# A change to a kernel

A Trainium2 kernel in raw Bass. Each change is traced through the code before it is run; then its result is given, and at the end why.

## The inputs

The reference program's inputs, by name, type and shape:

~~~text
L0_attn_x: float32 [4, 2048, 256]
L0_attn_norm_w: float32 [256]
L0_attn_norm_b: float32 [256]
L0_attn_W_in: float32 [256, 512]
L0_attn_W_gate: float32 [256, 512]
L0_attn_W_dt: float32 [512, 512]
L0_attn_b_dt: float32 [512]
L0_attn_W_B: float32 [512, 16]
L0_attn_W_C: float32 [512, 16]
L0_attn_A_log: float32 [512, 16]
L0_attn_W_out: float32 [512, 256]
L0_ffn_Wr: float32 [8, 256]
L0_ffn_W1: float32 [8, 256, 1024]
L0_ffn_b1: float32 [8, 1024]
L0_ffn_W2: float32 [8, 1024, 256]
L0_ffn_b2: float32 [8, 256]
L0_c: float32 [4, 256]
L0_wmod: float32 [256, 1536]
L1_attn_Wq: float32 [256, 256]
L1_attn_Wk: float32 [256, 256]
L1_attn_Wv: float32 [256, 256]
L1_attn_Wbeta: float32 [256, 16]
L1_attn_b_beta: float32 [16]
L1_attn_Wo: float32 [256, 256]
L1_attn_b_o: float32 [256]
L1_attn_ln_g: float32 [256]
L1_attn_ln_b: float32 [256]
L1_ffn_v_first: float32 [4, 512, 256]
L1_ffn_capital_shares: float32 [3]
L1_ffn_ln1_w: float32 [256]
L1_ffn_ln1_b: float32 [256]
L1_ffn_ln2_w: float32 [256]
L1_ffn_ln2_b: float32 [256]
L1_ffn_Wr: float32 [256, 256]
L1_ffn_Wv: float32 [256, 256]
L1_ffn_Wo: float32 [256, 256]
L1_ffn_Ws: float32 [256, 256]
L1_ffn_K_rwkv: float32 [2, 256, 1024]
L1_ffn_V_rwkv: float32 [2, 1024, 256]
L1_ffn_conf_rwkv: float32 [2, 256]
L1_ffn_W1: float32 [256, 256]
L1_ffn_W2: float32 [256, 256]
L1_ffn_W3: float32 [256, 256]
L1_ffn_conf_trans: float32 [256]
L1_ffn_w_diff: float32 [256]
L1_ffn_W_aff: float32 [256, 3]
L1_ffn_W_bridge: float32 [256, 256]
L1_c: float32 [4, 256]
L1_wmod: float32 [256, 1536]
~~~

## The kernel

This version passes the check below. Parts that the changes do not touch are left out, as marked.

~~~python
import math
from contextlib import ExitStack
import concourse.bass as bass
from concourse import mybir
F32 = mybir.dt.float32
F32R = mybir.dt.float32r
ALU = mybir.AluOpType
ACT = mybir.ActivationFunctionType
AX = mybir.AxisListType.X
P = 128
B, T, C = 4, 2048, 256
CT = 512
NT = CT // P
NCH = B * T // CT
CPB = T // CT
KC = C // P
# ... lines 17 to 20 left out
E_MOE = 8
EPS = 1e-5
# ... lines 23 to 65 left out
        self.t, self.full, self.free, self.uses, self.last = tensor, full, free, uses, last
    def fills_before(self, chunk, use):
        if use in self.last:
# ... lines 69 to 72 left out
class Signal:
    def __init__(self, sem, n, first=0):
        self.sem, self.n, self.first = sem, n, first
    def at(self, chunk, k):
        return (chunk - self.first) * self.n + k
class Lane:
    pass
class Own:
    def __init__(self, eng, sig, chunk):
        self.eng, self.sig, self.chunk, self.k = eng, sig, chunk, 0
    def mark(self, instruction):
        self.k += 1
        instruction.then_inc(self.sig.sem, 1)
        return self.k
    def wait(self, k=None):
        self.eng.wait_ge(self.sig.sem, self.sig.at(self.chunk, self.k if k is None else k))
    def step(self, instruction):
        self.mark(instruction)
        self.wait()
    def end(self):
        assert self.k == self.sig.n, f"{self.k} own steps, {self.sig.n} stated"
# ... lines 94 to 102 left out
    at = 0
# ... lines 104 to 110 left out
def since(eng, sig, chunk, k=0):
    if sig.at(chunk, k) > 0:
        eng.wait_ge(sig.sem, sig.at(chunk, k))
PACE = {
# ... lines 115 to 132 left out
    },
    "act": {
        "w_w_s_t": 25, "w_high0": 32, "w_high1": 40, "w_high2": 47, "w_high3": 51, "w_high4": 64, "w_high5": 83,
# ... lines 136 to 155 stand in the diff
    },
    "dve": {
        "w_rows": -27, "w_sums": 8, "w_columns": 90, "xnl0": 1, "xnl1": 3, "clip0": 20, "clip1": 20, "clip2":
        20, "clip3": 20, "a_stats": 98, "low0": 119, "low1": 120, "router": 121, "prob": 121, "ffn0": 145,
        "ffn1": 146, "x2": 158, "end_a_stats": 103, "end_low0": 110, "end_low1": 110, "end_router": 111,
# ... lines 161 to 203 left out
def build(nc, w, out):
    ctx = ExitStack()
    with ctx:
# ... lines 207 to 216 left out
        def over(name, shape, at, dt=F32, skip=0):
            where[name] = where[at] + skip
            return nc.alloc_sbuf_tensor_at(name, list(shape), dt, offset=where[name])
# ... lines 220 to 222 left out
        def signal(name, n, first=0):
            return Signal(sem(name), n, first)
# ... lines 225 to 241 left out
        modrow = [over("modrow0", [B, len(MADE[0]) * C], "z")]
        gate = sb("gate", [P, DB, CT])
        acc = sb("acc", [P, NT, DI])
        n0 = sb("n0", [P, NT, C])
        bcs = over("bcs", [2 * DS, CT], "hs", skip=4 * (DB - 1) * CT)
        yT = over("yT", [P, DB, CT], "hs", skip=4 * DB * CT)
        bb = sb("bb", [P, 2, CT])
        xb = [sb(f"xb{k}", [P, NT, C]) for k in range(NX)]
# ... lines 250 to 256 stand in the diff
        w_in_t = over("w_in_t", [P, DB, C], "f1h")
        w_s_t = over("w_s_t", [P, KC, C], "f1l")
        w_bc_in = over("w_bc_in", [P, DB, 2 * DS], "f1l", skip=4 * KC * C)
        w_s = over("w_s", [P, KC, C], "f1h")
        w_2 = over("w_2", [P, KC, C], "f1h", skip=4 * KC * C)
        hid = sb("hid", [P, NHB, CT])
        rows_f = over("rows_f", [8, CT], "hid", skip=4 * (NHB - 1) * CT)
# ... lines 264 to 305 left out
        mhalf = sb("mhalf", [P, NT])
# ... lines 307 to 323 left out
        st_f, mv_f, rs_f = sb("st_f", [P, NT, 6]), sb("mv_f", [P, NT, 2]), sb("rs_f", [P, NT])
        nm_f, nb_f = sb("nm_f", [P, NT]), sb("nb_f", [P, NT])
        carrier = sb("carrier", [P, 2])
        lg = sb("lg", [P, NT, E_MOE])
        lg_m = sb("lg_m", [P, NT])
# ... lines 329 to 333 left out
        psum = {name: ctx.enter_context(nc.psum_tensor(f"ps_{name}", [P, CT], F32))
# ... lines 335 to 339 left out
        def bank_at(chunk, use):
            return last_bank_of[use] if chunk == NCH - 1 and use in last_bank_of else bank_of[use]
# ... lines 342 to 346 left out
        def fill(eng, chunk, use):
            b = bank_at(chunk, use)
            if b.fills_before(chunk, use) > CREDIT:
                eng.wait_ge(b.free, b.fills_before(chunk, use))
            return b
        def take(eng, chunk, use):
            b = bank_at(chunk, use)
            eng.wait_ge(b.full, b.fills_with(chunk, use))
            return b
        def used(eng, chunk, use):
            b = bank_at(chunk, use)
            eng.wait_ge(b.free, b.fills_with(chunk, use))
# ... lines 359 to 387 left out
        s_state = signal("s_state", DS)
        s_wout = signal("s_wout", 16)
        s_wog = signal("s_wog", 1)
# ... lines 391 to 403 stand in the diff
        for X, tag, first in ((X_ALL, "", 0), (X_LAST, "_last", NCH - 1)):
# ... lines 405 to 414 stand in the diff
            X.x_bx = signal(f"x_bx{tag}", 2, first)
            X.x_sl = signal(f"x_sl{tag}", KC, first)
            X.x_xb = signal(f"x_xb{tag}", 1, first)
            X.x_x3 = signal(f"x_x3{tag}", 1, first)
            X.x_th = signal(f"x_th{tag}", 1, first)
            X.x_sg = signal(f"x_sg{tag}", 1, first)
            X.x_sq = signal(f"x_sq{tag}", 2 * NHB, first)
            X.x_hfree = signal(f"x_hfree{tag}", 2 * (NHB - 1), first)
# ... lines 423 to 516 left out
        def step_of(dve):
            def step(ins):
                done[0] += 1
                ins.then_inc(u_dve, 1)
                dve.wait_ge(u_dve, done[0])
# ... lines 522 to 581 left out
        with nc.Block() as block:
            @block.sync
            def _(sp):
                for semaphore in [x for b in bank.values() for x in (b.full, b.free)]:
# ... lines 586 to 588 left out
                for n in range(2):
                    for at, m, src in pieces[n]:
                        sp.dma_start(staged(n)[:, :, at:at + m], src).then_inc(u_stage[n], 16)
                for dst, src in ((cols[:, 0:2], col(w["L0_attn_norm_w"])), (cols[:, 2:4], col(w["L0_attn_norm_b"]))):
                    sp.dma_start(dst, src).then_inc(u_nw, 16)
                for dst, src in folded:
                    sp.dma_start(dst, src).then_inc(u_fold, 16)
                sp.dma_start(xb[0][:, :, :], x_v[0:1].rearrange("a p t m -> p (a t) m")).then_inc(s_xin.sem, 16)
                for dst, src in small:
                    sp.dma_start(dst, src).then_inc(u_load, 16)
# ... lines 599 to 680 left out
            def _(dve):
# ... lines 682 to 689 left out
                def split_w_in():
                    dve.wait_ge(u_stage[0], stage_filled(0))
                    dve.wait_ge(u_nw, 32)
                    for c in range(KC):
                        ins = scaled_split(w_in, c, staged(0)[:, c, :])
# ... lines 695 to 697 left out
                def split_w_dt():
                    for m in range(KC):
                        dve.wait_ge(u_prod, m + 1)
                        ins = scaled_split(w_dt, m, psum[("A1", "B3")[m]][:, :])
# ... lines 702 to 762 left out
        with nc.Block() as block:
            @block.sync
            def _(sp):
                def load_x(i, dst, sig):
                    sp.dma_start(dst[:, :, :], x_v[i:i + 1].rearrange("a p t m -> p (a t) m")).then_inc(sig.sem, 16)
# ... lines 768 to 778 left out
                def step(i, name, k):
                    if name == "unit":
                        s, d = k // DB, k % DB
                        if d == 0 and 1 <= s < DS - 1:
                            inputs_made(sp, i, s)
                            load_b(i, s + 1)
                        if (s, d) == (DS // 4, 1) and i % CPB == 0:
                            since_x1(sp, i)
                            sp.dma_start(w_out[:, :, :], kp(w["L0_attn_W_out"])).then_inc(s_wout.sem, 16)
# ... lines 788 to 819 left out
                def slot_out(j, name):
                    if j == 0:
                        sp.wait_ge(u_mods, 32)
                    sp.dma_start(ws_out[SLOTS.index(name) % 2][:, :, :], kp(w_down[name])).then_inc(s_wo[name].sem, 16)
# ... lines 824 to 842 left out
                def x_stream(j):
# ... lines 844 to 850 left out
                    for h, name in enumerate(("rv", "sw")):
# ... lines 852 to 855 left out
                        else:
                            take(sp, j, f"wo{h}")
                            take(sp, j, f"wo{1 - h}")
                            sp.dma_start(w_last[name][:, :, :, :].bitcast(F32).rearrange("p h k m -> p (h k m)"),
                                         w_split[SLOTS.index(name)]).then_inc(s_w_last[name].sem, 16)
# ... lines 861 to 885 left out
                def w_stream(_):
                    yield "fold"
                    for dst, src in ((w_s, w["L1_ffn_Ws"]), (w_2, w["L1_ffn_W2"])):
                        sp.dma_start(dst[:, :, :], kp(src)).then_inc(u_fold, 16)
                    for n in range(NSLOT + 1):
                        if n < NSLOT:
# ... lines 892 to 896 left out
                            for at, m, src in slots[n]:
                                sp.dma_start(wst[n % 2][:, :, at:at + m], src).then_inc(v_stage[n % 2], 16)
# ... lines 899 to 904 left out
                    sp.wait_ge(u_rows, 2)
                    sp.dma_start(mods[:, LAYER_ROWS[0] * C:], modrow[1][:, 0:LAYER_ROWS[1] * C]).then_inc(u_mods, 16)
                weave(PACE["sp"], step, n_stream, f_stream, x_stream, w_stream)
# ... lines 908 to 918 stand in the diff
                    if d == 0:
                        pool.wait_ge(s_bb[s % 2].sem, s_bb[s % 2].at(i, 16 * (s // 2 + 1)))
                    pool.tensor_tensor(bu[:, u % 4, :], z[:, d, :], bb[:, s % 2, :], ALU.mult)\
                        .then_inc((s_bu if s else s_bu0).sem, 1)
                def step(i, name, k):
                    if name == "unit" and DB <= k < DS * DB:
                        used(pool, i, f"dA{k - 4}")
                        input_of(i, k)
                    if (name, k) == ("unit", DS * DB // 2) and i % CPB == 0:
                        mod_ready(pool, "s", i)
                        pool.wait_ge(s_wout.sem, s_wout.at(i // CPB, 16))
                        pool.tensor_tensor(w_out[:, :, :], w_out[:, :, :], per_tile(m_row("gA0"), DB), ALU.mult)\
                            .then_inc(s_wog.sem, 1)
                def n_stream(i):
                    own = Own(pool, o_pool_n, i)
# ... lines 934 to 966 left out
                    pool.wait_ge(s_gx.sem, s_gx.at(i, 1))
                    pool.tensor_tensor(x[:, :, :], x[:, :, :], n0[:, :, :], ALU.add).then_inc(s_xg.sem, 1)
# ... lines 969 to 987 stand in the diff
                    mod_ready(pool, "e", j)
                    take(pool, j, "h2T0")
                    take(pool, j, "h2T1")
                    pool.tensor_tensor(X.hA[:, :, :], X.nE[:, :, :], per_tile(m_row("cA1")), ALU.mult)\
                        .then_inc(X.x_part.sem, 1)
                    pool.wait_ge(X.x_part.sem, X.x_part.at(j, 1))
                    pool.tensor_tensor(X.hA[:, :, :], X.hA[:, :, :], per_tile(m_row("sA1o")), ALU.add)\
# ... lines 995 to 1007 left out
                def w_stream(_):
                    for n in range(NSLOT):
                        yield f"low{n}"
                        pool.wait_ge(v_high, n + 1)
                        pool.tensor_tensor(wsp[n % 2][:, 1], wst[n % 2][:, :, :], wsp[n % 2][:, 0].bitcast(F32),
                                           ALU.subtract).then_inc(v_low, 1)
                weave(PACE["pool"], step, n_stream, f_stream, x_stream, w_stream)
            @block.scalar
            def _(act):
                def apply(dst, src, rs, nb, sig):
                    for t in range(NT):
                        ins = act.activation(dst[:, t, :], src[:, t, :], ACT.Identity, scale=rs[:, t:t + 1],
                                             bias=nb[:, t:t + 1])
                    ins.then_inc(sig.sem, 1)
                def n_stream(i):
                    x = xb[i % NX]
                    for n, (ready, at) in enumerate(((s_xin, 16), (s_h0, 1))):
# ... lines 1025 to 1028 left out
                        for t in range(NT):
                            ins = act.activation(n0[:, t, :], x[:, t, :], ACT.Identity, accum_out=sum_s[:, t:t + 1])
                        ins.then_inc(s_sum.sem, 1)
                        yield f"sq{n}"
                        act.wait_ge(s_nm.sem, s_nm.at(i, n + 1))
                        for t in range(NT):
                            ins = act.activation(n0[:, t, :], x[:, t, :], ACT.Square, bias=nm_s[:, t:t + 1],
                                                 accum_out=sq_s[:, t:t + 1])
                        ins.then_inc(s_sq.sem, 1)
# ... lines 1038 to 1040 left out
                    for c in range(KC):
                        yield f"xn{c}"
                        b = take(act, i, f"xn{c}")
                        act.activation(xnh[:, c, :], b.t[:, :], ACT.Copy).then_inc(s_xnh.sem, 1)
# ... lines 1045 to 1050 left out
                    act.activation(bcs[:, :], b.t[0:2 * DS, :], ACT.Identity, bias=in_col[0:2 * DS, 2 * DB:2 * DB + 1])\
                       .then_inc(b.free, 1)
                    for k in range(DB):
                        yield f"dt{k}"
                        b = take(act, i, f"dt{k}")
                        act.activation(dt[:, k, :], b.t[:, :], ACT.Exp, bias=bdt_col[:, k:k + 1]).then_inc(b.free, 1)
                    for k in range(DB):
# ... lines 1058 to 1061 left out
                        act.activation(gate[:, k, :], b.t[:, :], ACT.Silu, bias=in_col[:, DB + k:DB + k + 1])\
                           .then_inc(b.free, 1)
# ... lines 1064 to 1068 left out
                    act.activation(ctok[:, :, :], b.t[:, 0:NT * 2 * DS].rearrange("p (t c) -> p t c", t=NT),
                                   ACT.Copy).then_inc(b.free, 1)
                    for k in range(DB):
                        yield f"z{k}"
                        b = take(act, i, f"z{k}")
                        act.activation(z[:, k, :], b.t[:, :], ACT.Identity, bias=in_col[:, k:k + 1])\
                           .then_inc(b.free, 1)
                    for k in range(DB):
                        yield f"softplus{k}"
                        act.wait_ge(s_clip.sem, s_clip.at(i, k + 1))
                        act.activation(dt[:, k, :], dt[:, k, :], ACT.Ln, bias=1.0).then_inc(s_dt.sem, 1)
                def step(i, name, k):
                    if name == "unit":
                        s, d = k // DB, k % DB
                        if d == 2 and s >= 1:
                            for u in (s * DB - 2, s * DB - 1):
                                used(act, i, f"dA{u}")
                            act.activation(state[:, s - 1, :], hs[:, (s - 1) % 2, :, CT - 1], ACT.Copy)\
                               .then_inc(s_state.sem, 1)
                        if s < DS:
                            if s == 0:
                                act.wait_ge(s_dt.sem, s_dt.at(i, d + 1))
                            b = fill(act, i, f"dA{k}")
                            act.activation(b.t[:, :], dt[:, d, :], ACT.Exp, scale=a_neg[:, d, s:s + 1])\
                               .then_inc(b.full, 1)
                        if DB + 2 <= k < DB + 2 + NT:
                            t = k - DB - 2
                            b = take(act, i, f"hT{t}")
                            if t == 0:
                                used(act, i, "ct")
                                if i:
                                    take(act, i - 1, "y2")
                                    take(act, i - 1, "y3")
                            act.activation(acc[:, t, :], b.t[:, :], ACT.Copy, scale=ctok[:, t, 0:1])\
                               .then_inc(b.free, 1)
                def to_rows(j, use, rows):
                    b = take(act, j, use)
                    act.activation(rows[:, :], b.t[0:8, :], ACT.Copy).then_inc(b.free, 1)
                def f_stream(j):
                    yield "a_norm"
# ... lines 1109 to 1111 left out
                    act.wait_ge(f_rs.sem, f_rs.at(j, 1))
                    apply(nF, xb[j % NX], rs_f, nb_f, f_n)
                    for k in range(KC):
# ... lines 1115 to 1131 stand in the diff
                        b = take(act, j, f"c{k}")
                        hidden_free(act, j, "c", k)
                        act.activation(hid[:, k, :], b.t[:, :], ACT.Identity, bias=b1_col[:, k:k + 1])\
                           .then_inc(b.free, 1)
# ... lines 1136 to 1144 left out
                    for t in range(NT):
                        ins = act.activation(pb[:, t, :], m_row("gB0b"), ACT.Copy, scale=prob[:, t:t + 1])
                    ins.then_inc(f_pb.sem, 1)
                def turned(j, use, k, scale, shift):
                    X = lane_of(j)
                    b = take(act, j, f"{use}{k}")
                    act.activation(X.ff[:, k, :], b.t[:, :], ACT.Identity, scale=scale, bias=shift).then_inc(b.free, 1)
                def affine(n, k):
# ... lines 1153 to 1162 stand in the diff
                    if j == 0:
                        for k in range(2):
                            act.wait_ge(v_store[k], 16 * NSLOT // 2)
                    since(act, X.x_x5, j)
                    act.wait_ge(X.x_rs.sem, X.x_rs.at(j, 1))
                    apply(X.nE, xb[j % NX], X.rs_x, X.nb_x, X.x_n)
# ... lines 1169 to 1174 left out
                    act.activation(logit, logit, ACT.Tanh, scale=0.5).then_inc(X.x_th.sem, 1)
                    act.wait_ge(X.x_th.sem, X.x_th.at(j, 1))
                    act.activation(X.bx[:, :, :].rearrange("p t (h d) -> p t h d", h=NH),
                                   logit.unsqueeze(3).to_broadcast([P, NT, NH, HD]),
                                   ACT.Identity, scale=0.5, bias=0.5).then_inc(X.x_bx.sem, 1)
                    for k in range(KC):
                        yield f"kvT{k}"
                        b = take(act, j, f"kvT{k}")
                        act.activation(X.ca[:, k, :], b.t[:, :], ACT.Copy).then_inc(b.free, 1)
                    yield "q"
                    take(act, j, "kvT0")
                    take(act, j, "kvT1")
                    act.activation(X.qx[:, :, :].rearrange("p t (h d) -> p t h d", h=NH),
                                   X.sm[:, :, 0:NH].unsqueeze(3).to_broadcast([P, NT, NH, HD]),
                                   ACT.Copy).then_inc(X.x_bx.sem, 1)
                    yield "j_norm"
                    act.wait_ge(X.x_rs.sem, X.x_rs.at(j, 4))
# ... lines 1192 to 1201 stand in the diff
                        act.activation(X.cb[:, k, :], b.t[:, :], ACT.Tanh, scale=0.5).then_inc(b.free, 1)
                    for k in range(KC):
                        yield f"sW{k}"
                        b = take(act, j, f"sW{k}")
                        act.activation(X.ca[:, k, :], b.t[:, :], ACT.Tanh, scale=0.5).then_inc(b.free, 1)
                    yield "m_norm"
                    act.wait_ge(X.x_rs.sem, X.x_rs.at(j, 5))
# ... lines 1209 to 1218 stand in the diff
                    used(act, j, "bidsT")
                    act.activation(X.sg[:, :, :], X.bl[:, :, 0:4], ACT.Sigmoid).then_inc(X.x_sg.sem, 1)
                    for name in "op":
                        for k in range(NHB):
# ... lines 1223 to 1226 left out
                            act.activation(hid[:, k, :], b.t[:, :], ACT.Relu).then_inc(b.free, 1)
                            used(act, j, use)
                            act.activation(hid[:, k, :], hid[:, k, :], ACT.Square).then_inc(X.x_sq.sem, 1)
                def w_stream(_):
# ... lines 1231 to 1234 left out
                    for n in range(NSLOT):
# ... lines 1236 to 1239 left out
                        if n == SW:
                            act.wait_ge(u_prod, 4)
                            act.wait_ge(v_low, n - 1)
                            act.activation(wst[n % 2][:, :, 0:C], psum["B3"][:, :].rearrange("p (m c) -> p m c", m=KC),
                                           ACT.Copy).then_inc(v_sw, 1)
                            act.wait_ge(v_sw, 1)
                        act.activation(wsp[n % 2][:, 0], wst[n % 2][:, :, :], ACT.Copy).then_inc(v_high, 1)
# ... lines 1247 to 1263 stand in the diff
                                                          in1=scale, op0=ALU.subtract, op1=ALU.mult))
                def finish(dst, src, rs, shift, sig):
                    for t in range(NT):
                        ins = dve.scalar_tensor_tensor(out=dst[:, t, :], in0=src[:, t, :], scalar=rs[:, t:t + 1],
                                                       in1=shift(t), op0=ALU.mult, op1=ALU.add)
                    ins.then_inc(sig.sem, 1)
                def pair(b):
                    return b.t[:, :].rearrange("p (t c) -> p t c", t=2)
                def read_out(i, s, t):
# ... lines 1273 to 1275 left out
                    dve.scalar_tensor_tensor(out=acc[:, t, :], in0=b.t[:, :], scalar=ctok[:, t, s:s + 1],
                                             in1=acc[:, t, :], op0=ALU.mult, op1=ALU.add).then_inc(b.free, 1)
                def n_stream(i):
                    for c in range(KC):
# ... lines 1280 to 1282 left out
                        dve.tensor_tensor(xnl[:, c, :], b.t[:, :], xnh[:, c, :].bitcast(F32), ALU.subtract)\
                           .then_inc(b.free, 1)
# ... lines 1285 to 1289 left out
                def step(i, name, k):
                    if name == "unit":
                        s, d = k // DB, k % DB
                        if d == 0 and 2 <= s < DS:
                            dve.wait_ge(s_state.sem, s_state.at(i, s - 1))
                        if (s, d) == (2, 0):
                            take(dve, i, f"hT{NT - 2}")
                            take(dve, i, f"hT{NT - 1}")
                        if s < DS:
                            if s:
                                dve.wait_ge(s_bu.sem, s_bu.at(i, k + 1 - DB))
                            else:
                                dve.wait_ge(s_bu0.sem, s_bu0.at(i, k + 1))
                            if i % CPB:
                                dve.wait_ge(s_state.sem, s_state.at(i - 1, s + 1))
                            if k == DB - 1:
                                used(dve, i, "ct")
                            b = take(dve, i, f"dA{k}")
                            dve.tensor_tensor_scan(hs[:, s % 2, d, :], b.t[:, :], bu[:, k % 4, :],
                                                   state[:, s, d:d + 1] if i % CPB else 0.0, ALU.mult, ALU.add)\
                               .then_inc(b.free, 1)
                        if s >= 2:
                            read_out(i, s - 1, d)
                    if name == "y":
                        if k == 0:
                            dve.wait_ge(s_state.sem, s_state.at(i, DS))
                        used(dve, i, f"gt{k}")
                        b = take(dve, i, f"y{k}")
                        dve.tensor_tensor(yT[:, k, :], b.t[:, :], gate[:, k, :], ALU.mult).then_inc(b.free, 1)
                    if name == "out":
                        dve.wait_ge(s_xg.sem, s_xg.at(i, 1))
                        b = take(dve, i, f"wo{k}")
                        tiles = xb[i % NX][:, 2 * k:2 * k + 2, :]
                        dve.tensor_tensor(tiles, pair(b), tiles, ALU.add).then_inc(b.free, 1)
                def f_stream(j):
                    own = Own(dve, o_dve_f, j)
                    own_step = own.step
# ... lines 1327 to 1346 stand in the diff
                    own_step(dve.reciprocal(lg_m[:, :], lg_m[:, :]))
                    dve.tensor_tensor(prob[:, :], lg_m[:, :], lg[:, :, E_MOE - 1], ALU.mult).then_inc(f_prob.sem, 1)
                    for p in range(2):
# ... lines 1350 to 1353 left out
                        for t in (2 * p, 2 * p + 1):
                            ins = dve.scalar_tensor_tensor(out=nn1[:, t, :], in0=b.t[:, t % 2 * C:(t % 2 + 1) * C],
                                                           scalar=prob[:, t:t + 1], in1=m_row("gB0"),
                                                           op0=ALU.mult, op1=ALU.mult)
                        ins.then_inc(b.free, 1)
# ... lines 1359 to 1362 left out
                    dve.tensor_tensor(x1[:, :, :], x1[:, :, :], nn1[:, :, :], ALU.add).then_inc(f_x2.sem, 1)
                    own.end()
                def x_stream(j):
                    X = lane_of(j)
                    own = Own(dve, X.o_dve, j)
                    own_step = own.step
# ... lines 1369 to 1379 stand in the diff
                        own_step(dve.tensor_copy(X.sm[:, t, :], b.t[:, C:NQ]))
                        dve.tensor_tensor(X.nn[:, t, :].rearrange("p (h d) -> p h d", h=NH),
                                          b.t[:, 0:C].rearrange("p (h d) -> p h d", h=NH),
                                          X.sm[:, t, NH:2 * NH].unsqueeze(2).to_broadcast([P, NH, HD]), ALU.mult)\
                           .then_inc(b.free, 1)
                    yield "beta"
                    dve.tensor_tensor(X.sm[:, :, 2 * NH:3 * NH], X.sm[:, :, 2 * NH:3 * NH],
                                      bbeta_row[:, :].unsqueeze(1).to_broadcast([P, NT, NH]), ALU.add)\
                       .then_inc(X.x_sm.sem, 1)
                    for k in range(KC):
# ... lines 1390 to 1394 left out
                        dve.tensor_tensor_scan(X.cb[:, k, :], b.t[:, :], X.ca[:, k, :],
                                               state_l[:, k:k + 1] if j % CPB else 0.0, ALU.mult, ALU.add)\
                           .then_inc(b.free, 1)
                        used(dve, j, f"btT{k}")
                        dve.tensor_copy(state_l[:, k:k + 1], X.cb[:, k, CT - 1:CT]).then_inc(X.x_sl.sem, 1)
                        yield f"qs{k}"
                        b = take(dve, j, f"qsT{k}")
                        dve.tensor_tensor(X.ca[:, k, :], X.cb[:, k, :], b.t[:, :], ALU.mult).then_inc(b.free, 1)
                    for p in range(2):
                        yield f"ao{p}"
                        b = take(dve, j, f"ao{p}")
                        dve.wait_ge(X.x_h2.sem, X.x_h2.at(j, 1))
                        dve.tensor_tensor(X.hA[:, 2 * p:2 * p + 2, :], pair(b), X.hA[:, 2 * p:2 * p + 2, :], ALU.add)\
                           .then_inc(b.free, 1)
# ... lines 1409 to 1417 stand in the diff
                    dve.wait_ge(X.x_rs.sem, X.x_rs.at(j, 2))
# ... lines 1419 to 1434 stand in the diff
                    for k in range(KC):
                        yield f"v{k}"
                        b = take(dve, j, f"v{k}")
                        used(dve, j, f"r{k}")
                        dve.scalar_tensor_tensor(out=X.cb[:, k, :], in0=X.cb[:, k, :], scalar=1.0, in1=b.t[:, :],
                                                 op0=ALU.add, op1=ALU.mult).then_inc(b.free, 1)
                    for p in range(2):
                        yield f"att{p}"
                        b = take(dve, j, f"att{p}")
                        dve.tensor_tensor(X.hA[:, 2 * p:2 * p + 2, :], pair(b), X.hA[:, 2 * p:2 * p + 2, :], ALU.add)\
                           .then_inc(b.free, 1)
# ... lines 1446 to 1452 stand in the diff
                    yield "bids"
                    b = take(dve, j, "bidsT")
                    dve.tensor_copy(X.bl[:, :, :], b.t[:, 0:NT * 8].rearrange("p (t e) -> p t e", t=NT))\
                       .then_inc(b.free, 1)
                    for k in range(KC):
# ... lines 1458 to 1460 left out
                        dve.scalar_tensor_tensor(out=X.ca[:, k, :], in0=X.ca[:, k, :], scalar=1.0, in1=b.t[:, :],
                                                 op0=ALU.add, op1=ALU.mult).then_inc(b.free, 1)
# ... lines 1463 to 1482 left out
                    def add_expert(outs, e, earlier):
                        for use in earlier:
                            used(dve, j, use)
                        for t in range(NT):
# ... lines 1487 to 1489 left out
                            ins = dve.scalar_tensor_tensor(out=X.hA[:, t, :], in0=b.t[:, t % 2 * C:(t % 2 + 1) * C],
                                                           scalar=X.coef[:, t, e:e + 1], in1=X.hA[:, t, :],
                                                           op0=ALU.mult, op1=ALU.add)
                            if t % 2:
                                ins.then_inc(b.free, 1)
# ... lines 1495 to 1522 left out
            def _(pe):
# ... lines 1524 to 1571 left out
                def step(i, name, k):
                    if name == "unit" and k >= DB:
                        s, t = k // DB - 1, k % DB
                        use = f"hT{s * NT + t}"
                        b = fill(pe, i, use)
                        if t == 0:
                            for u in (s * DB + DB - 2, s * DB + DB - 1):
                                used(pe, i, f"dA{u}")
                        for d in range(DB):
                            last = turn(b.t[:, d * P:(d + 1) * P], hs[:, s % 2, d, t * P:(t + 1) * P])
                        last.then_inc(b.full, 1)
                    if name == "y":
                        for use in (DS * NT - 2, DS * NT - 1):
                            used(pe, i, f"hT{use}")
                        b = fill(pe, i, f"y{k}")
                        for t in range(NT):
                            last = turn(b.t[:, t * P:(t + 1) * P], acc[:, t, k * P:(k + 1) * P])
                        last.then_inc(b.full, 1)
                    if name == "out":
                        if k == 0:
                            pe.wait_ge(s_wog.sem, s_wog.at(i // CPB, 1))
                        for d in range(DB):
                            used(pe, i, f"y{d}")
                        by_token(i, f"wo{k}", yT, w_out, DB, k)
# ... lines 1596 to 1600 left out
                def from_f(j, use, wh, wl, lo, high, low):
                    b = fill(pe, j, use)
                    split3(b.t[:, :], [wh[:, k, lo:lo + P] for k in range(KC)], [wl[:, k, lo:lo + P] for k in range(KC)],
                           [high[:, k, :] for k in range(KC)], [low[:, k, :] for k in range(KC)]).then_inc(b.full, 1)
# ... lines 1605 to 1615 left out
                def down(j, outs, slot, k, free=None):
# ... lines 1617 to 1628 left out
                    if k < NHB - 1 and free:
                        last.then_inc(free.sem, 1)
                def f_stream(j):
                    for k in range(KC):
                        yield f"h1T{k}"
# ... lines 1634 to 1636 left out
                            pe.wait_ge(v_sw, 1)
                            pe.wait_ge(v_late, 1)
                        if j >= 2:
# ... lines 1640 to 1646 stand in the diff
                        up(j, f"c{k}", f"ffn_{k // HB}", k, f1h, f1l)
                        if k == 0:
                            yield "routerT"
                            logits_by_token(j, "router", "routerT", rows_f)
# ... lines 1651 to 1655 left out
                def x_stream(j):
# ... lines 1657 to 1692 left out
                    for k in range(KC):
                        yield f"xlT{k}"
                        if k == 0:
                            pe.wait_ge(X.x_n.sem, X.x_n.at(j, 2))
                        turns(j, f"xlT{k}", X.nn, k)
                    rv, sw = (w_last[n] if j == NCH - 1 else ws_in[SLOTS.index(n) % 2] for n in ("rv", "sw"))
# ... lines 1699 to 1705 stand in the diff
                        from_f(j, f"v{k}", rv[:, 0], rv[:, 1], C + k * P, X.fh, X.fl)
                    for k in range(KC):
                        yield f"sW{k}"
                        if k == 0:
                            slot_ready(pe, j, "sw")
                        from_f(j, f"sW{k}", sw[:, 0], sw[:, 1], k * P, X.fh, X.fl)
# ... lines 1712 to 1717 left out
                    for k in range(KC):
                        yield f"hhT{k}"
                        if k == 0:
# ... lines 1721 to 1727 stand in the diff
                    yield "bidsT"
                    logits_by_token(j, "bids", "bidsT", X.rows_x)
                    yield "tw1"
                    from_f(j, "tw1", sw[:, 0], sw[:, 1], C + P, X.fh, X.fl)
# ... lines 1732 to 1748 left out
                def w_stream(_):
# ... lines 1750 to 1762 left out
                                             w_2[:, k, :], start=k == 0, stop=k == KC - 1)
                    last.then_inc(u_prod, 1)
                    yield "columns"
# ... lines 1766 to 1772 stand in the diff
    from concourse import mybir as _mybir
    from concourse.bass_utils import run_bass_kernel_spmd as _run
    nc = _bacc.Bacc("TRN2", target_bir_lowering=False, num_devices=1)
# ... lines 1776 to 1787 left out
~~~

## The check

Each version is built for the chip and then run in the instruction-level simulator with its race detector on. The run must end, and the outputs must be finite and agree with the reference within bounds. A version can fail by a data race, a semaphore race, a deadlock, NaN or inf, wrong values, a read of memory that it has not written, or a refusal by the build. The simulator fills memory that was never written with NaN and refuses most reads of bytes that still belong to an earlier tile.

## Change 1, to the kernel above

~~~diff
--- before.py
+++ after.py
@@ -136,20 +136,16 @@
         "w_high6": 86, "w_high7": 90, "sum0": -55, "sq0": -37, "norm0": -32, "sum1": -21, "sq1": -17, "norm1":
         -7, "xn0": -6, "xn1": -6, "bc": -4, "dt0": -4, "dt1": -4, "dt2": -4, "dt3": -4, "gate0": -4, "gate1":
         -4, "gate2": -2, "gate3": -1, "ct": 2, "z0": 5, "z1": 6, "z2": 8, "z3": 10, "softplus0": 10,
-        "softplus1": 16, "softplus2": 21, "softplus3": 21, "a_norm": 92, "h1T0": 96, "h1T1": 98, "h1h0": 99,
-        "h1h1": 100, "router": 108, "lexp": 119, "c0": 121, "c1": 122, "c2": 123, "c3": 124, "c4": 126, "c5":
+        "softplus1": 16, "softplus2": 21, "softplus3": 21, "a_norm": 92, "h1T0": 96, "h1T1": 98, "router": 108, "lexp": 119, "c0": 121, "c1": 122, "c2": 123, "c3": 124, "c4": 126, "c5":
         126, "c6": 130, "c7": 133, "gelu0": 137, "gelu1": 137, "pb": 146, "end_a_norm": 103, "end_h1T0": 103,
-        "end_h1T1": 103, "end_h1h0": 103, "end_h1h1": 103, "end_router": 103, "end_lexp": 103, "end_c0": 103,
+        "end_h1T1": 103, "end_router": 103, "end_lexp": 103, "end_c0": 103,
         "end_c1": 103, "end_c2": 105, "end_c3": 106, "end_c4": 108, "end_c5": 117, "end_c6": 122, "end_c7": 122,
         "end_gelu0": 123, "end_gelu1": 137, "end_pb": 137, "e_norm": 183, "h2T0": 186, "h2T1": 186, "beta": 188,
-        "kvT0": 188, "kvT1": 188, "q": 189, "j_norm": 203, "xlT0": 206, "xlT1": 206, "xlh0": 207, "xlh1": 216,
-        "r0": 230, "r1": 231, "sW0": 233, "sW1": 234, "m_norm": 238, "hhT0": 241, "hhT1": 243, "hhh0": 243,
-        "hhh1": 243, "bids": 245, "sg": 246, "o0": 247, "o1": 248, "o2": 252, "o3": 254, "o4": 255, "o5": 258,
+        "kvT0": 188, "kvT1": 188, "q": 189, "j_norm": 203, "xlT0": 206, "xlT1": 206, "r0": 230, "r1": 231, "sW0": 233, "sW1": 234, "m_norm": 238, "hhT0": 241, "hhT1": 243, "bids": 245, "sg": 246, "o0": 247, "o1": 248, "o2": 252, "o3": 254, "o4": 255, "o5": 258,
         "o6": 258, "o7": 261, "p0": 264, "p1": 267, "p2": 267, "p3": 270, "p4": 272, "p5": 275, "p6": 278, "p7":
         279, "last_e_norm": 155, "last_h2T0": 157, "last_h2T1": 159, "last_beta": 161, "last_kvT0": 162,
-        "last_kvT1": 162, "last_q": 163, "last_j_norm": 180, "last_xlT0": 249, "last_xlT1": 292, "last_xlh0":
-        292, "last_xlh1": 292, "last_r0": 292, "last_r1": 292, "last_sW0": 292, "last_sW1": 302, "last_m_norm":
-        325, "last_hhT0": 325, "last_hhT1": 335, "last_hhh0": 337, "last_hhh1": 344, "last_bids": 382,
+        "last_kvT1": 162, "last_q": 163, "last_j_norm": 180, "last_xlT0": 249, "last_xlT1": 292, "last_r0": 292, "last_r1": 292, "last_sW0": 292, "last_sW1": 302, "last_m_norm":
+        325, "last_hhT0": 325, "last_hhT1": 335, "last_bids": 382,
         "last_sg": 386, "last_o0": 388, "last_o1": 388, "last_o2": 411, "last_o3": 411, "last_o4": 411,
         "last_o5": 436, "last_o6": 442, "last_o7": 455, "last_p0": 455, "last_p1": 464, "last_p2": 464,
         "last_p3": 476, "last_p4": 485, "last_p5": 493, "last_p6": 496, "last_p7": 539,
@@ -250,7 +246,6 @@
         modraw = [over("modraw0", [B, 6 * C], "xb1"), over("modraw1", [B, 6 * C], "xb2")]
         f1h = sb("f1h", [P, KC, CT], F32R)
         f1l = sb("f1l", [P, KC, CT], F32R)
-        ff1 = over("ff1", [P, KC, CT], "f1l")
         nF = over("nF", [P, NT, C], "f1h")
         nn1 = over("nn1", [P, NT, C], "f1h")
         pb = over("pb", [P, NT, C], "f1l")
@@ -391,13 +386,11 @@
         f_mv = signal("f_mv", 1)
         f_rs = signal("f_rs", 1)
         f_n = signal("f_n", 1)
-        f_pow = signal("f_pow", 1)
+        f_pow = signal("f_pow", 3)
         f_prob = signal("f_prob", 1)
         f_pb = signal("f_pb", 1)
         f_xb = signal("f_xb", 1)
         f_fh = signal("f_fh", KC)
-        f_fl = signal("f_fl", KC)
-        f_lsub = signal("f_lsub", 1)
         f_lexp = signal("f_lexp", 1)
         f_gelu = signal("f_gelu", 2)
         f_x2 = signal("f_x2", 1)
@@ -405,10 +398,9 @@
             X.x_mv = signal(f"x_mv{tag}", 5, first)
             X.x_rs = signal(f"x_rs{tag}", 5, first)
             X.x_n = signal(f"x_n{tag}", 3, first)
-            X.x_pow = signal(f"x_pow{tag}", 3, first)
+            X.x_pow = signal(f"x_pow{tag}", 11, first)
             X.x_h = signal(f"x_h{tag}", 1, first)
             X.x_fh = signal(f"x_fh{tag}", 2 * KC, first)
-            X.x_fl = signal(f"x_fl{tag}", 2 * KC, first)
             X.x_part = signal(f"x_part{tag}", 1, first)
             X.x_h2 = signal(f"x_h2{tag}", 1, first)
             X.x_sm = signal(f"x_sm{tag}", 1, first)
@@ -908,11 +900,13 @@
                 sp.wait_ge(s_out.sem, s_out.at(NCH, 0))
             @block.gpsimd
             def _(pool):
-                def rstd(rs, sig):
+                def rstd(own, rs, mv, sig):
+                    own.step(pool.tensor_scalar(rs[:, :], mv[:, :, 1], 1.0, EPS, ALU.mult, ALU.add))
                     pool.tensor_tensor(rs[:, :], rs[:, :], mhalf[:, :], ALU.pow).then_inc(sig.sem, 1)
-                def rstd_and_bias(rs, nm, nb, own_sig, at, sig):
-                    pool.tensor_tensor(rs[:, :], rs[:, :], mhalf[:, :], ALU.pow).then_inc(own_sig.sem, 1)
-                    pool.wait_ge(own_sig.sem, at)
+                def rstd_and_bias(own, rs, nm, nb, mv, sig):
+                    own.mark(pool.tensor_scalar(nm[:, :], mv[:, :, 0], -1.0, None, ALU.mult))
+                    own.step(pool.tensor_scalar(rs[:, :], mv[:, :, 1], 1.0, EPS, ALU.mult, ALU.add))
+                    own.step(pool.tensor_tensor(rs[:, :], rs[:, :], mhalf[:, :], ALU.pow))
                     pool.tensor_tensor(nb[:, :], nm[:, :], rs[:, :], ALU.mult).then_inc(sig.sem, 1)
                 def input_of(i, u):
                     s, d = u // DB, u % DB
@@ -969,19 +963,20 @@
                 def f_stream(j):
                     yield "rstd_a"
                     pool.wait_ge(f_mv.sem, f_mv.at(j, 1))
-                    rstd_and_bias(rs_f, nm_f, nb_f, f_pow, f_pow.at(j, 1), f_rs)
+                    rstd_and_bias(Own(pool, f_pow, j), rs_f, nm_f, nb_f, mv_f, f_rs)
                     yield "x_prob"
                     pool.wait_ge(f_pb.sem, f_pb.at(j, 1))
                     pool.tensor_tensor(xb[j % NX][:, :, :], xb[j % NX][:, :, :], pb[:, :, :], ALU.add)\
                         .then_inc(f_xb.sem, 1)
                 def x_stream(j):
                     X = lane_of(j)
+                    own = Own(pool, X.x_pow, j)
                     def norm(k):
                         pool.wait_ge(X.x_mv.sem, X.x_mv.at(j, k + 1))
                         if k in (0, 3, 4):
-                            rstd_and_bias(X.rs_x, X.nm_x, X.nb_x, X.x_pow, X.x_pow.at(j, (0, 3, 4).index(k) + 1), X.x_rs)
+                            rstd_and_bias(own, X.rs_x, X.nm_x, X.nb_x, X.mv_x, X.x_rs)
                         else:
-                            rstd(X.rs_x, X.x_rs)
+                            rstd(own, X.rs_x, X.mv_x, X.x_rs)
                     yield "rstd_e"
                     norm(0)
                     yield "h2"
@@ -1115,17 +1110,13 @@
                         yield f"h1T{k}"
                         b = take(act, j, f"h1T{k}")
                         scale, shift = modulation(0, k, j)
-                        act.activation(ff1[:, k, :], b.t[:, :], ACT.Identity, scale=scale, bias=shift)\
-                           .then_inc(b.free, 1)
-                    for k in range(KC):
-                        yield f"h1h{k}"
-                        used(act, j, f"h1T{k}")
-                        act.activation(f1h[:, k, :], ff1[:, k, :], ACT.Copy).then_inc(f_fh.sem, 1)
+                        act.activation(f1h[:, k, :], b.t[:, :], ACT.Identity, scale=scale, bias=shift)
+                        act.activation(b.t[:, :], b.t[:, :], ACT.Identity, scale=scale, bias=shift).then_inc(f_fh.sem, 1)
                     yield "router"
                     hidden_free(act, j, "c", NHB - 1)
                     to_rows(j, "router", rows_f)
                     yield "lexp"
-                    act.wait_ge(f_lsub.sem, f_lsub.at(j, 1))
+                    used(act, j, "routerT")
                     act.activation(lg[:, :, :], lg[:, :, :], ACT.Exp).then_inc(f_lexp.sem, 1)
                     for k in range(NHB):
                         yield f"c{k}"
@@ -1153,10 +1144,11 @@
                     return cols[:, n + k:n + k + 1], cols[:, n + 2 + k:n + 3 + k]
                 def modulation(n, k, j):
                     return [mod_col[:, m, k, j // CPB:j // CPB + 1] for m in (n, n + 1)]
-                def high(j, use, k):
+                def turned_high(j, use, k, scale, shift):
                     X = lane_of(j)
-                    used(act, j, f"{use}{k}")
-                    act.activation(X.fh[:, k, :], X.ff[:, k, :], ACT.Copy).then_inc(X.x_fh.sem, 1)
+                    b = take(act, j, f"{use}{k}")
+                    act.activation(X.fh[:, k, :], b.t[:, :], ACT.Identity, scale=scale, bias=shift)
+                    act.activation(b.t[:, :], b.t[:, :], ACT.Identity, scale=scale, bias=shift).then_inc(X.x_fh.sem, 1)
                 def x_stream(j):
                     X = lane_of(j)
                     yield "e_norm"
@@ -1192,10 +1184,7 @@
                     apply(X.nn, X.hA, X.rs_x, X.nb_x, X.x_n)
                     for k in range(KC):
                         yield f"xlT{k}"
-                        turned(j, "xlT", k, *affine(4, k))
-                    for k in range(KC):
-                        yield f"xlh{k}"
-                        high(j, "xlT", k)
+                        turned_high(j, "xlT", k, *affine(4, k))
                     for k in range(KC):
                         yield f"r{k}"
                         b = take(act, j, f"r{k}")
@@ -1209,10 +1198,7 @@
                     apply(X.nn, X.hA, X.rs_x, X.nb_x, X.x_n)
                     for k in range(KC):
                         yield f"hhT{k}"
-                        turned(j, "hhT", k, *affine(8, k))
-                    for k in range(KC):
-                        yield f"hhh{k}"
-                        high(j, "hhT", k)
+                        turned_high(j, "hhT", k, *affine(8, k))
                     yield "bids"
                     to_rows(j, "bids", X.rows_x)
                     yield "sg"
@@ -1247,17 +1233,14 @@
                 weave(PACE["act"], step, n_stream, f_stream, x_stream, w_stream)
             @block.vector
             def _(dve):
-                def stats(own, src, st, mv, rs, sig, nm=None):
+                def stats(own, src, st, mv, sig):
                     for t in range(NT):
                         own.mark(dve.bn_stats(st[:, t, :], src[:, t, :]))
                     own.wait()
                     dve.memset(carrier[:, :], 0.0)
                     for t in range(NT):
                         ins = dve.bn_aggr(mv[:, t, :], st[:, t, :])
-                    own.step(ins)
-                    if nm is not None:
-                        dve.tensor_scalar(nm[:, :], mv[:, :, 0], -1.0, None, ALU.mult)
-                    dve.tensor_scalar(rs[:, :], mv[:, :, 1], EPS, None, ALU.add).then_inc(sig.sem, 1)
+                    ins.then_inc(sig.sem, 1)
                 def centre(own, dst, src, mv, scale):
                     for t in range(NT):
                         own.mark(dve.scalar_tensor_tensor(out=dst[:, t, :], in0=src[:, t, :], scalar=mv[:, t, 0:1],
@@ -1327,20 +1310,19 @@
                     x1 = xb[j % NX]
                     yield "a_stats"
                     since_x1(dve, j + 1)
-                    stats(own, x1, st_f, mv_f, rs_f, f_mv, nm_f)
+                    stats(own, x1, st_f, mv_f, f_mv)
                     for c in range(KC):
                         yield f"low{c}"
                         dve.wait_ge(f_fh.sem, f_fh.at(j, c + 1))
-                        dve.tensor_tensor(f1l[:, c, :], ff1[:, c, :], f1h[:, c, :].bitcast(F32), ALU.subtract)\
-                           .then_inc(f_fl.sem, 1)
+                        b = bank_at(j, f"h1T{c}")
+                        dve.tensor_tensor(f1l[:, c, :], b.t[:, :], f1h[:, c, :].bitcast(F32), ALU.subtract)\
+                           .then_inc(b.free, 1)
                     yield "router"
                     b = take(dve, j, "routerT")
-                    dve.tensor_copy(lg[:, :, :], b.t[:, 0:NT * 8].rearrange("p (t e) -> p t e", t=NT))\
-                       .then_inc(b.free, 1)
-                    used(dve, j, "routerT")
-                    own_step(dve.tensor_reduce(lg_m[:, :], lg[:, :, :], AX, ALU.max))
-                    dve.tensor_tensor(lg[:, :, :], lg[:, :, :], lg_m[:, :].unsqueeze(2).to_broadcast([P, NT, E_MOE]),
-                                      ALU.subtract).then_inc(f_lsub.sem, 1)
+                    logits = b.t[:, 0:NT * 8].rearrange("p (t e) -> p t e", t=NT)
+                    own_step(dve.tensor_reduce(lg_m[:, :], logits, AX, ALU.max))
+                    dve.tensor_tensor(lg[:, :, :], logits, lg_m[:, :].unsqueeze(2).to_broadcast([P, NT, E_MOE]),
+                                      ALU.subtract).then_inc(b.free, 1)
                     yield "prob"
                     dve.wait_ge(f_lexp.sem, f_lexp.at(j, 1))
                     own_step(dve.tensor_reduce(lg_m[:, :], lg[:, :, :], AX, ALU.add))
@@ -1369,11 +1351,12 @@
                     x = xb[j % NX]
                     def low(k, c):
                         dve.wait_ge(X.x_fh.sem, X.x_fh.at(j, KC * k + c + 1))
-                        dve.tensor_tensor(X.fl[:, c, :], X.ff[:, c, :], X.fh[:, c, :].bitcast(F32), ALU.subtract)\
-                           .then_inc(X.x_fl.sem, 1)
+                        b = bank_at(j, f"{('xlT', 'hhT')[k]}{c}")
+                        dve.tensor_tensor(X.fl[:, c, :], b.t[:, :], X.fh[:, c, :].bitcast(F32), ALU.subtract)\
+                           .then_inc(b.free, 1)
                     yield "e_stats"
                     dve.wait_ge(f_x2.sem, f_x2.at(j, 1))
-                    stats(own, x, X.st_x, X.mv_x, X.rs_x, X.x_mv, X.nm_x)
+                    stats(own, x, X.st_x, X.mv_x, X.x_mv)
                     for t in range(NT):
                         yield f"kq{t}"
                         b = take(dve, j, f"kq{t}")
@@ -1409,9 +1392,10 @@
                     yield "h_stats"
                     for p in range(2):
                         used(dve, j, f"ao{p}")
-                    stats(own, X.hA, X.st_x, X.mv_x, X.rs_x, X.x_mv)
+                    stats(own, X.hA, X.st_x, X.mv_x, X.x_mv)
                     yield "h_norm"
                     mod_ready(dve, "e", j)
+                    dve.wait_ge(X.x_mv.sem, X.x_mv.at(j, 2))
                     centre(own, X.nn, X.hA, X.mv_x, m_row("gA1w"))
                     own.wait()
                     dve.wait_ge(X.x_xb.sem, X.x_xb.at(j, 1))
@@ -1419,16 +1403,17 @@
                     finish(x, X.nn, X.rs_x, lambda t: x[:, t, :], X.x_x3)
                     yield "i_stats"
                     dve.wait_ge(X.x_x3.sem, X.x_x3.at(j, 1))
-                    stats(own, x, X.st_x, X.mv_x, X.rs_x, X.x_mv)
+                    stats(own, x, X.st_x, X.mv_x, X.x_mv)
                     yield "i_norm"
                     mod_ready(dve, "i", j)
+                    dve.wait_ge(X.x_mv.sem, X.x_mv.at(j, 3))
                     centre(own, X.hA, x, X.mv_x, m_row("cB1"))
                     own.wait()
                     dve.wait_ge(X.x_rs.sem, X.x_rs.at(j, 3))
                     finish(X.hA, X.hA, X.rs_x, lambda t: m_row("sB1"), X.x_h)
                     yield "j_stats"
                     dve.wait_ge(X.x_h.sem, X.x_h.at(j, 1))
-                    stats(own, X.hA, X.st_x, X.mv_x, X.rs_x, X.x_mv, X.nm_x)
+                    stats(own, X.hA, X.st_x, X.mv_x, X.x_mv)
                     for c in range(KC):
                         yield f"lowx{c}"
                         low(0, c)
@@ -1446,7 +1431,7 @@
                     yield "m_stats"
                     for p in range(2):
                         used(dve, j, f"att{p}")
-                    stats(own, X.hA, X.st_x, X.mv_x, X.rs_x, X.x_mv, X.nm_x)
+                    stats(own, X.hA, X.st_x, X.mv_x, X.x_mv)
                     for c in range(KC):
                         yield f"lowh{c}"
                         low(1, c)
@@ -1640,7 +1625,8 @@
                             used(pe, j - 2, f"p{6 + k}")
                         turns(j, f"h1T{k}", nF, k)
                     yield "router"
-                    pe.wait_ge(f_fl.sem, f_fl.at(j, KC))
+                    for k in range(KC):
+                        used(pe, j, f"h1T{k}")
                     from_f(j, "router", narrow["router"]["h"], narrow["router"]["l"], 0, f1h, f1l)
                     for k in range(NHB):
                         yield f"c{k}"
@@ -1699,7 +1685,8 @@
                     for k in range(KC):
                         yield f"r{k}"
                         if k == 0:
-                            pe.wait_ge(X.x_fl.sem, X.x_fl.at(j, KC))
+                            for c in range(KC):
+                                used(pe, j, f"xlT{c}")
                             slot_ready(pe, j, "rv")
                         from_f(j, f"r{k}", rv[:, 0], rv[:, 1], k * P, X.fh, X.fl)
                         yield f"v{k}"
@@ -1721,7 +1708,8 @@
                             pe.wait_ge(X.x_n.sem, X.x_n.at(j, 3))
                         turns(j, f"hhT{k}", X.nn, k)
                     yield "bids"
-                    pe.wait_ge(X.x_fl.sem, X.x_fl.at(j, 2 * KC))
+                    for k in range(KC):
+                        used(pe, j, f"hhT{k}")
                     from_f(j, "bids", narrow["bids"]["h"], narrow["bids"]["l"], 0, X.fh, X.fl)
                     yield "tw0"
                     from_f(j, "tw0", sw[:, 0], sw[:, 1], C, X.fh, X.fl)
@@ -1766,7 +1754,7 @@
                     pe.wait_ge(u_rows, 2)
                     mod_columns(pe, 1, psum["B1"])
                 weave(PACE["pe"], step, n_stream, f_stream, x_stream, w_stream)
-OWN = {"pool_n": 5, "dve_f": 8, "dve_x": 51}
+OWN = {"pool_n": 5, "dve_f": 7, "dve_x": 46}
 def kernel(**inputs):
     import numpy as _np
     import concourse.bacc as _bacc
~~~

### Trace

1. Hunks in order.
 - PACE: the ACT entries h1h, xlh and hhh go.
 - Buffers: `ff1` (over `f1l`) goes; `nF` and `nn1` stay over `f1h`, `pb` over `f1l`.
 - Signals: `f_pow` goes 1 to 3 and `x_pow` 3 to 11; `f_fl`, `f_lsub` and `x_fl` go.
 - Pool: `rstd` and `rstd_and_bias` now make eps-add and negated mean from `mv`.
 - ACT: h1T, xlT and hhT write the rounded high part to `f1h`/`X.fh` and the full value back into PSUM; lexp waits on routerT's free.
 - DVE: `stats` ends at bn_aggr; the lows read PSUM and post `b.free`; router reads its logits in PSUM; two `x_mv` waits are added.
 - PE: waits on `used(...)` replace `f_fl`/`x_fl`.
 - OWN: dve_f 8 to 7, dve_x 51 to 46.

2. Counts. `rstd_and_bias` makes one mark and two steps, so 3; norms 0, 3 and 4 give 9. `rstd` makes one step, and norms 1 and 2 give 2. The sum is 11, as stated, and `f_pow` is 3. Each stats call drops from 5 own marks to 4: five calls take 51 to 46, one call takes 8 to 7. In f_stream, 4 + max + sum + reciprocal is 7. The counts agree.

3. Is Pool's arithmetic ordered? The first op writes `nm`, the second `rs`; each `own.step` waits for all k so far, so pow sees the new `rs` and the last product sees both operands. All operands (`mv`, `nm`, `rs`, `mhalf`) are SBUF, so GpSimd's lack of PSUM access is not touched.

4. Can DVE overwrite `mv_x` while Pool reads it? After h_stats, DVE waits `X.x_rs.at(j, 2)` before finish, and i_norm waits `at(j, 3)`. For norm 3, ACT waits x_rs 4, writes `X.nn`, PE turns it, ACT posts `x_fh`, and DVE's low waits on that before m_stats. Norm 4 has the same chain through hhT. Norm 0 feeds e_norm, whose output PE needs before later DVE work. `mv_f` runs through f_rs, f_n, h1T and f_fh. Those links are in place.

5. Does `centre` read `mv_x` fresh on DVE? The DRAIN alone does not make a same-engine read-after-write safe, as the Trainium skill's VectorE page states. The added `dve.wait_ge(X.x_mv.sem, X.x_mv.at(j, 2))` and `at(j, 3)` cover it.

6. Router. `own_step(dve.tensor_reduce(lg_m, logits, ...))` completes before the subtraction, which posts `b.free`. Only one tensor input is in PSUM, so the operands are legal. ACT's `used(act, j, "routerT")` then orders Exp after the new `lg`. The bank is not refilled between the two reads, as free is posted on the second.

7. The ACT pair on one bank: `act.activation(f1h[:, k, :], b.t[:, :], ...)` then `act.activation(b.t[:, :], b.t[:, :], ...).then_inc(f_fh.sem, 1)`. The second writes what the first reads, with no wait between them; ScalarE is strict FIFO, so the increment on the second covers both, as in the existing loops `for t in range(NT): ins = ...; ins.then_inc`, where the last of a run signals the rest. Output is fp32 into PSUM, which is allowed. DVE waits `f_fh.at(j, c + 1)` before touching the bank, so there is no ACT/DVE bank overlap. PE's `used(pe, j, "h1T0")` and `"h1T1"` follow DVE's f1l write and, through it, f1h.

8. The removed blocks carried waits. The old order on ACT was: take h1T0, write `ff1[:, 0]`; take h1T1, write `ff1[:, 1]`; only then h1h0 writing `f1h[:, 0]`. So the first f1h write came after `take(act, j, "h1T1")`. Now f1h[:, 0, :] is written straight after `take(act, j, "h1T0")`. Question: do those bytes still have a reader?

9. `nF = over("nF", [P, NT, C], "f1h")`. NT = 4 and C = 256, so nF is 4096 bytes per partition at f1h's start; f1h is KC = 2 by CT = 512, also 4096 bytes. f1h[:, 0, :] is bytes 0 to 2047, which are nF tiles t = 0 and t = 1 entire. PE makes h1T1 by `turns(j, f"h1T{k}", nF, k)` with k = 1, turning the second 128 columns of nF's tiles. For t = 0 those are bytes 512 to 1023, for t = 1 bytes 1536 to 2047. Both lie inside f1h[:, 0, :].

10. What orders PE's h1T1 reads before ACT's f1h[:, 0] write? In this loop, ACT waits before that write only for h1T0's full count, posted by h1T0's last transpose. PE issues h1T1 after that, and h1T1's full count is taken by ACT only at yield "h1T1", after the write. A reverse wait, PE holding h1T1 for ACT, would exist only if both uses shared a bank; then the read would certainly see overwritten data. In this loop, neither direction protects the read. For j = 0, for a middle j and for j = NCH - 1 = 15 the code is the same, so it happens every chunk. The `f1l` side is different: the old `ff1` lay there and never met nF.

11. The analogous place is xlT and hhT: PE turns `X.nn`, ACT writes `X.fh[:, 0]` after the first turn. Where X.fh and X.nn lie is in the left-out lines, so nothing follows there.

12. Banks are held longer: h1T0 is freed at DVE's low0 (119) rather than at ACT's h1T0 (96). If another use of that bank fell between, with DVE work depending on it before 119, a cycle could form. The bank map and PE's pace are left out, so this remains open and is not the basis of the verdict.

13. Weighing: the counts, the Pool move and the router hold, and the PSUM in-place write likely does. The fault is the aliasing of nF and f1h: ACT's write of f1h[:, 0, :] and PE's reads of nF for h1T1 touch the same bytes with no order. It is met in the first f_stream, and the race detector should report it before any output comparison. A deadlock from longer bank holding is the lesser possibility. The forecast is a data race in SBUF.

Verdict before the run: it fails with a data race (chance of passing: 4 in 100).

### Result

The version failed with a data race.

~~~text
RaceCondition: Single-core race (core 0)
WRITE(f1h_85) without proper synchronization with prior op READ(nF_87) which is PE instruction #11835, but this WRITE is only synchronized with PE instructions through #11834.
Prior Instruction I-40073 :  PE Matmult wait:S[free_F1]>=106 out=[dt.float32@ps_B1_set:[[512, 128], [1, 128]]] in=[dt.float32@ident_153_set:[[128, 128], [1, 128]], dt.float32@nF_87_set+128:[[1024, 128], [1, 128]]] start_tensor_calc=True stop_tensor_calc=True is_transpose=True tile_size=(128, 128) tile_position=(0, 0) 
Current Instruction I-12541 : ACT Activation wait:S[full_F0]>=107 out=[dt.float32r@f1h_85_set:[[1024, 128], [1, 512]]] in=[dt.float32@ps_B0_set:[[512, 128], [1, 512]], dt.float32@mod_col_160_set+11:[[32, 128], [1, 1]], dt.float32@mod_col_160_set+3:[[32, 128], [1, 1]], 0] func=ActivationFunctionType.Identity 
~~~

## Trying a fix

Steps 8 to 10 found this fault: ACT's I-12541 writes `f1h` after `ps_B0`'s count 107, which covers PE only through #11834, while #11835 still reads `nF` at +128 into `ps_B1`. The write must follow h1T1's full count; the xlT and hhT loops lost the same order.

~~~diff
--- before.py
+++ after.py
@@ -1109,4 +1109,6 @@
                     for k in range(KC):
                         yield f"h1T{k}"
+                        take(act, j, f"h1T{k}")
+                    for k in range(KC):
                         b = take(act, j, f"h1T{k}")
                         scale, shift = modulation(0, k, j)
@@ -1185,4 +1187,6 @@
                     for k in range(KC):
                         yield f"xlT{k}"
+                        take(act, j, f"xlT{k}")
+                    for k in range(KC):
                         turned_high(j, "xlT", k, *affine(4, k))
                     for k in range(KC):
@@ -1199,4 +1203,6 @@
                     for k in range(KC):
                         yield f"hhT{k}"
+                        take(act, j, f"hhT{k}")
+                    for k in range(KC):
                         turned_high(j, "hhT", k, *affine(8, k))
                     yield "bids"
~~~

Both transposes of each pair are now complete before ACT writes either high half, and the lows follow those writes, as before the change. ACT's first wait for each second transpose keeps its place, and no signal count moves. The first bank is held until both are taken, so a shared bank or a refill between the pair would deadlock. That, and a fault hidden behind the first, are the remaining risks; a pass is likelier. Chance of passing: 77 in 100.

The patched version passed the check.

The run confirms that the patched version passes; it was not run on a chip. The h1T hunk cures the reported race and gives up the overlap of ACT's first high-half eviction with the second transpose. The xlT and hhT hunks restore the old order as a precaution. Whether `X.fh` or `X.fl` meets `X.nn` rests on left-out lines, so those two waits may be more order than needed.

## Why change 1 failed

A write into bytes laid over a producer's input must be ordered after every earlier read of the bytes that it overwrites, not only after the reads that made the value being written. The rule comes from the code's overlay and the message; the skill pages add that engines run independently and synchronize only through semaphores.

In the passing kernel, h1T evictions went to `ff1` over `f1l`, and the later h1h loop wrote `f1h`. On a chip the overwrite could likewise come before PE's read, giving wrong activations; not run there.

The trace in hindsight. The forecast of a data race in SBUF was right, and steps 8 to 10 decided it.

Step 10's "so it happens every chunk" and step 13's "It is met in the first f_stream" are not borne out. The message's `mod_col` operand at offset 3 is `j // CPB` = 3 for m = 0 and k = 0, so the reported write is in one of chunks 12 to 15. The printed lines do not show why no earlier chunk was reported. The pace has separate "end_" entries and `bank_at` can give the last chunk another bank, so the order of events need not be the same for every j.

Step 11, on `X.fh` and `X.nn`, stays open: the patched version adds waits there, so its pass cannot tell whether they were needed. Step 12's longer bank holding did not deadlock in the patched version, which keeps it.

To carry over. When an eviction is redirected from a scratch buffer into a buffer that overlays the producer's input, check that each write is ordered, directly or through other waits, after every read of the bytes that it overwrites, including the reads for later outputs of the loop.
